# A change to a kernel

A Trainium2 kernel in raw Bass. Each change is traced through the code before it is run; then its result is given, and at the end why.

## The inputs

The reference program's inputs, by name, type and shape:

~~~text
x: float32 [32, 64, 512]
ctx_768: float32 [32, 512, 384]
mask_BxS2_bf1: bool [32, 512]
L0_xattn_Wq: float32 [512, 512]
L0_xattn_Wk: float32 [384, 512]
L0_xattn_Wv: float32 [384, 512]
L0_xattn_Wo: float32 [512, 512]
L0_attn_wq: float32 [512, 512]
L0_attn_wk: float32 [512, 512]
L0_attn_wv: float32 [512, 512]
L0_attn_wo: float32 [512, 512]
L0_ffn_w_router: float32 [512]
L0_ffn_W1: float32 [512, 2048]
L0_ffn_b1: float32 [2048]
L0_ffn_W2: float32 [2048, 512]
L0_ffn_b2: float32 [512]
~~~

## The kernel

This version passes the check below. Parts that the changes do not touch are left out, as marked.

~~~python
from contextlib import ExitStack
import numpy as np
import concourse.bass as bass
from concourse import mybir
F32 = mybir.dt.float32
F32R = mybir.dt.float32r
U8 = mybir.dt.uint8
U32 = mybir.dt.uint32
ALU = mybir.AluOpType
ACT = mybir.ActivationFunctionType
AX_X = mybir.AxisListType.X
P = 128
# ... lines 13 to 25 left out
def perceiver_layer(nc, x, ctxT, mask, wq, wk, wv, wo, aq, ak, av, ao, router, w1, b1, w2, b2,
                    cos_tab, sin_tab, causal, same_in, before_in, fold_in, slot_in, row_in, out):
    B, SQ, D = x.shape
    _, C, SK = ctxT.shape
    HD = D // HEADS
    DT, CT, KT = D // P, C // P, SK // P
    G = B * SQ // P
    BPG = P // SQ
    CH = 4
    NCH = G // CH
# ... lines 36 to 41 left out
    with stack:
# ... lines 43 to 47 left out
        psum = stack.enter_context(nc.psum_tensor("psum", [P, 8, 512], F32))
        bank = [psum[:, i, :] for i in range(8)]
# ... lines 50 to 54 left out
        ident = always("ident", [P, P], F32)
# ... lines 56 to 75 left out
        wq_h, wq_l = m("wq_h", [P, DT, D], F32R), m("wq_l", [P, DT, D], F32R)
        wo_r = m("wo_r", [P, DT, D], F32)
        xn = m("xn", [P, CH, D], F32)
        xnT_h, xnT_l = m("xnT_h", [P, DT, CH * P], F32R), m("xnT_l", [P, DT, CH * P], F32R)
# ... lines 80 to 83 left out
        s_x = [sem(f"p1_x{i}") for i in range(NCH)]
        s_id = sem("p1_id")
        s_eps = sem("p1_eps")
        s_st, s_var, s_sd, s_rs, s_xn = sem("p1_st"), sem("p1_var"), sem("p1_sd"), sem("p1_rs"), sem("p1_xn")
        s_rc = sem("p1_rc")
        s_tr, s_hi, s_lo = sem("p1_tr"), sem("p1_hi"), sem("p1_lo")
        s_q, s_qm, s_qe = sem("p1_q"), sem("p1_qm"), sem("p1_qe")
# ... lines 91 to 174 left out
        def pe_scores(pe, g, q, first, last=False):
# ... lines 176 to 183 left out
            for c in range(2):
                for r in range(4):
                    rows = slice(r * HD, (r + 1) * HD)
# ... lines 187 to 206 left out
        def pe_exchanged_values(pe, g, q, first=False):
# ... lines 208 to 212 left out
        def pe_turn(pe, g, q, r):
# ... lines 214 to 217 left out
            for kt in range(KT):
                ins = pe.transpose(T_bank[:, kt * P:(kt + 1) * P], prob[:, r, kt * P:(kt + 1) * P], ident[:])
# ... lines 220 to 233 left out
        def pe_group(pe, g, q, first=False):
# ... lines 235 to 271 left out
        def act_norm(act, g, q, r):
            s = 4 * (GPT * g + q) + r
            act.wait_ge(s_ri, s + 1)
            act.activation(prob[:, r, :], prob[:, r, :], ACT.Copy, scale=rinv[:, r:r + 1]).then_inc(s_pn, 1)
        def act_turn(act, g, q, r):
# ... lines 277 to 280 left out
            act.activation(PT[:, r, :, :].rearrange("p k n -> p (k n)"), T_bank, ACT.Copy).then_inc(s_Pt, 1)
# ... lines 282 to 284 left out
        def act_outputs(act, g, q, lag, first=False, place=PV_bank):
# ... lines 286 to 289 left out
            act.activation(outputs_part(OT_h, z), place[:, 0:2 * SQ].rearrange("p (c n) -> p c n", c=2),
                           ACT.Copy).then_inc(s_Oh, 1)
        def act_item(act, g, q, m):
            act.wait_ge(s_KV, 4 * (GPT * g + q) + 5 + m)
            act.activation(item_place(q, m), KV_bank[m % 2], ACT.Copy).then_inc(s_Ve, 1)
        def act_group(act, g, q, first=False):
# ... lines 296 to 332 left out
        def dve_max(dve, g, q, r, first=False, last=False):
# ... lines 334 to 346 left out
        def dve_outputs(dve, g, q, lag, place=PV_bank):
            z = (q - lag) % GPT
            dve.wait_ge(s_Oh, GPT * g + q - lag + 1)
            dve.tensor_tensor(outputs_part(OT_l, z), place[:, 0:2 * SQ].rearrange("p (c n) -> p c n", c=2),
                              outputs_part(OT_h, z).bitcast(F32), ALU.subtract).then_inc(s_Ol, 1)
# ... lines 352 to 354 left out
        def dve_blocks(dve, g, q, r, first=False):
# ... lines 356 to 366 left out
        def dve_group(dve, g, q, first=False):
# ... lines 368 to 484 left out
        def pool_ctx(pool, g, b, first):
# ... lines 486 to 494 left out
            pool.tensor_tensor(y[:, 1], ctx_r[:], y[:, 0].bitcast(F32), ALU.subtract).then_inc(s_cx, 1)
# ... lines 496 to 504 left out
            pool.wait_ge(s_mraw[b % BPG], (g + b // BPG) * 16 + 16)
            if not (first and b < 2):
                pool.wait_ge(s_mx, 8 * (n - 1))
            settle(pool)
            pool.tensor_scalar(mbias[:, b % BPG, :], mask8[:, b % BPG, :], -1.0, -BIG, ALU.add, ALU.mult).then_inc(s_mb, 1)
        def pool_split(pool, h, l, r, pieces=range(DT)):
            for k in pieces:
                pool.tensor_scalar(h[:, k], r[:, k], 1.0, None, ALU.mult).then_inc(s3_wp, 1)
        def pool_rest(pool, h, l, r, done):
            pool.wait_ge(s3_wp, done)
            for k in range(DT):
                pool.tensor_tensor(l[:, k], r[:, k], h[:, k].bitcast(F32), ALU.subtract).then_inc(s3_wp, 1)
        def pool_tile(pool, g, first=False, last=False):
            for b in range(1, 2 if last else 3):
                pool_ctx(pool, g, b, first)
                pool_mask(pool, g, b, first)
                pool_q(pool, g, b, first)
        def tiles(eng, tile):
            tile(0, True, False)
            with eng.Fori(1, G - 1) as g:
                tile(g, False, False)
            tile(G - 1, False, True)
        m = Map(nc, ctx_at)
        qw_h = m("aq_h", [P, DT, D], F32R)
        qw_r = Map(nc, m.at)("aq_r", [P, DT, D], F32)
        qw_l = m("aq_l", [P, DT, D], F32R)
        kw_h_at = m.at
        kw_h = m("ak_h", [P, DT, D], F32R)
        kw_r = Map(nc, ctx_end)("ak_r", [P, DT, D], F32)
        rope = m("rope", [P, 2, SQ], F32)
        cmask = m("cmask", [P, 4, SQ], F32)
        masks_end = m.at
        xn3 = m("xn3", [P, D], F32)
        assert m.at <= ctx_end
        m = Map(nc, ctx_end)
        x3a_h, x3a_l = m("x3a_h", [P, 2, DT, P], F32R), m("x3a_l", [P, 2, DT, P], F32R)
        s3_w = [sem(f"p3_w{i}") for i in range(4)]
        s3_c = sem("p3_const")
        s3_wp, s3_wa, s3_wd = sem("p3_wp"), sem("p3_wa"), sem("p3_wd")
        s3_st, s3_ag, s3_mv = sem("p3_st"), sem("p3_ag"), sem("p3_mv")
        s3_sd, s3_rs, s3_cu, s3_xn = sem("p3_sd"), sem("p3_rs"), sem("p3_cu"), sem("p3_xn")
        def sp_start(sp):
            def weights(i, r, w):
                sp.dma_start(r[:], w.rearrange("(t p) n -> p t n", p=P)).then_inc(s_wkv[i], 16)
            def tokens(c):
                sp.dma_start(tok[:, c * CH:(c + 1) * CH, :], xt[:, c * CH:(c + 1) * CH, :]).then_inc(s_x[c], 16)
            for t in range(CH):
                sp.dma_start(tok[:, t, :], xt[:, t, :]).then_inc(s_x0[t], 16)
            for k in range(DT):
                sp.dma_start(wq_r[:, k, :], wq[k * P:(k + 1) * P, :]).then_inc(s_w[k], 16)
            tokens(1)
            weights(0, wk_r, wk)
            weights(1, wv_r, wv)
            tokens(2)
            sp_context(sp, 0, 0, True)
            tokens(3)
            weights(2, wo_r, wo)
            sp_context(sp, 0, 1, True)
        def pool_start(pool):
            pool.memset(ident[:], 0.0).then_inc(s_id, 1)
            pool.memset(epsb[:], LN_EPS).then_inc(s_eps, 1)
            pool.wait_ge(s_id, 1)
            pool.affine_select(out=ident[:], in_=ident[:], compare_op=ALU.not_equal, fill=1.0, base=0,
                               pattern=[[-1, P]], channel_multiplier=1).then_inc(s_id, 1)
            def split(i, r, h, l):
                pool.wait_ge(s_wkv[i], 16)
                pool.tensor_scalar(h[:], r[:], 1.0, None, ALU.mult).then_inc(s_pw, 1)
                pool.wait_ge(s_pw, 2 * i + 1)
                pool.tensor_tensor(l[:], r[:], h[:].bitcast(F32), ALU.subtract).then_inc(s_pw, 1)
                pool.wait_ge(s_pw, 2 * i + 2)
            for k in range(DT):
                pool.wait_ge(s_wh, k + 1)
                pool.tensor_tensor(wq_l[:, k, :], wq_r[:, k, :], wq_h[:, k, :].bitcast(F32),
                                   ALU.subtract).then_inc(s_wl, 1)
                pool.wait_ge(s_wl, k + 1)
            split(0, wk_r, wk_h, wk_l)
            split(1, wv_r, wv_h, wv_l)
            pool_ctx(pool, 0, 0, True)
            pool.wait_ge(s_cx, 2)
            pool_mask(pool, 0, 0, True)
# ... lines 585 to 590 stand in the diff
                dve.wait_ge(s_x[c] if c else s_x0[t], 16)
                dve.bn_stats(stats[:, t, :], tok[:, n, :]).then_inc(s_st, 1)
            def variances(first, last):
                for n in range(first, last):
                    dve.wait_ge(s_st, n + 1)
                    if n >= CH:
                        dve.wait_ge(s_rs, n // CH + 1)
                    dve.bn_aggr(mv[:, n % CH, :], stats[:, n % CH, :]).then_inc(s_var, 1)
            def factors(i, t):
                dve.wait_ge(s_sd, i + 1)
                factor = rstd if i < 2 else bank[0]
                if i >= 2:
                    dve.reciprocal(factor[:, t], rstd[:, t])
                dve.reciprocal(rstd[:, t], rstd[:, t]).then_inc(s_rc, 1)
# ... lines 605 to 612 stand in the diff
            statistics(1)
            variances(0, 2)
            factors(0, slice(0, 2))
# ... lines 616 to 635 stand in the diff
                act.activation(rstd[:, t], mv[:, t, 1], ACT.Sqrt, bias=epsb[:]).then_inc(s_sd, 1)
# ... lines 637 to 654 stand in the diff
                act.activation(wq_h[:, k, :], wq_r[:, k, :], ACT.Copy).then_inc(s_wh, 1)
            act.wait_ge(s_eps, 1)
# ... lines 657 to 670 stand in the diff
                    normalize(c + 2, CH * (c + 1), CH * (c + 2))
                    high(c + 1, 0)
                    high(c + 1, 1)
                for mt in range(DT):
                    act.wait_ge(s_qm, DT * c + mt + 1)
                    act.activation(
                        tok[:, c * CH:(c + 1) * CH, mt * P:(mt + 1) * P],
                        bank[4 + mt][:].rearrange("p (t n) -> p t n", t=CH), ACT.Copy,
                        scale=-SCALE).then_inc(s_qe, 1)
                if c + 1 < NCH:
                    high(c + 1, 2)
                    high(c + 1, 3)
            act.wait_ge(s_qe, DT * NCH)
            act.activation(warms[:, 3:4], epsb[:], ACT.Exp)
# ... lines 685 to 725 stand in the diff
                        for w, y in ((wq_h, xnT_h), (wq_h, xnT_l), (wq_l, xnT_h)):
                            ins = pe.matmul(bank[4 + mt][:], w[:, k, mt * P:(mt + 1) * P], y[:, k, :],
                                            start=(k == 0 and w is wq_h and y is xnT_h),
                                            stop=(k == DT - 1 and w is wq_l))
                        if k == DT - 1:
                            ins.then_inc(s_qm, 1)
                    if c and k < DT - 1:
                        ins.then_inc(s_q, 1)
                    if c == 0 and k == 2:
                        transpose(1, 0)
                    if c + 1 < NCH and k >= (1 if c else 2):
                        transpose(c + 1, k - 1)
                if c + 1 < NCH:
                    transpose(c + 1, DT - 1)
            pe.wait_ge(s_pw, 4)
            pe_item(pe, 0, -1, 0)
            pe_item(pe, 0, -1, 1)
            pe.wait_ge(s_qe, DT * NCH)
        def sp_cross(sp):
            tiles(sp, lambda g, first, last: sp_tile(sp, g, first, last))
            sp.wait_ge(s_cx, 2 * B)
            sp.dma_start(rope[:, 0, :], cos_tab).then_inc(s3_c, 16)
            sp.dma_start(rope[:, 1, :], sin_tab).then_inc(s3_c, 16)
            for i in range(BPG):
                rows = slice(i * SQ, (i + 1) * SQ)
                sp.dma_start(cmask[rows, :, :], causal.rearrange("q (a k) -> q a k", a=1).broadcast_to([SQ, 4, SQ])).then_inc(s3_c, 16)
            sp.wait_ge(s_S, GROUPS)
            sp.dma_start(ow_r[:], ao.rearrange("(t p) n -> p t n", p=P)).then_inc(s3_w[3], 16)
        def pool_cross(pool):
            tiles(pool, lambda g, first, last: pool_tile(pool, g, first, last))
            pool.wait_ge(s3_w[0], 16)
            pool.wait_ge(s_ex4[2], 256 * (G - 1))
            pool_split(pool, qw_h, qw_l, qw_r)
            pool_rest(pool, qw_h, qw_l, qw_r, DT)
            pool.wait_ge(s3_w[1], 16)
            pool.wait_ge(s_ex4[3], 256 * (G - 1))
            pool_split(pool, kw_h, kw_l, kw_r)
            pool.wait_ge(s_KV, ITEMS - 8)
            pool_rest(pool, kw_h, kw_l, kw_r, 3 * DT)
            pool.wait_ge(s3_w[2], 16)
            pool_split(pool, vw_h, vw_l, vw_r)
            pool_rest(pool, vw_h, vw_l, vw_r, 5 * DT)
        def pe_cross(pe):
            def first_tokens():
                pe.wait_ge(s_Pt, 8)
                pe_x(pe, 0, T_bank)
            def tile(g, first, last):
                for q in range(GPT - 1 if last else GPT):
                    if last and q == GPT - 2:
                        pe_last_group(pe, g, q, fill=first_tokens, filled=(s3_xl, 1))
                    elif last:
                        pe_last_group(pe, g, q)
                    else:
                        pe_group(pe, g, q, first)
            pe_item(pe, 0, -1, 2)
            pe_item(pe, 0, -1, 3)
            tiles(pe, tile)
            END = G - 1, GPT - 1
            pe.wait_ge(s_Ve, 2 * GROUPS - 1)
            pe_x(pe, 1, bank[2])
            pe_scores(pe, *END, False)
            pe_values(pe, *END)
            pe.wait_ge(s3_wp, 4 * DT)
            pe.wait_ge(s3_xl, 2)
            project_pair(pe, bank[2], 0, qw_h, qw_l, (0, 1)).then_inc(s3_Q, 1)
            pe_turn(pe, *END, 0)
            pe.wait_ge(s_Ve, 2 * GROUPS)
            project_pair(pe, bank[3], 0, qw_h, qw_l, (2, 3)).then_inc(s3_K, 1)
            pe_turn(pe, *END, 1)
            pe.wait_ge(s3_rq, 2)
            project_pair(pe, bank[2], 0, kw_h, kw_l, (0, 1)).then_inc(s3_Q, 1)
            pe_turn(pe, *END, 2)
            pe.wait_ge(s_mx, SLOTS)
            pe_x(pe, 2, bank[5])
            pe.wait_ge(s3_rk, 2)
            project_pair(pe, bank[3], 0, kw_h, kw_l, (2,))
            pe_turn(pe, *END, 3)
            project_pair(pe, bank[3], 0, kw_h, kw_l, (3,)).then_inc(s3_K, 1)
            pe_x(pe, 3, bank[7])
            pe_values(pe, G, 0, bank[4])
# ... lines 806 to 839 left out
        def dve_cross(dve):
            def first_tokens():
                dve_x(dve, 0, 0, T_bank)
            def tile(g, first, last):
                for q in range(GPT - 1 if last else GPT):
                    fill = None
                    if last and q == 1:
                        fill = lambda: shifts(dve, slice(0, G - 2), 1)
# ... lines 848 to 884 left out
        same, before, fold = m("same", [P, P], F32), m("before", [P, SQ], F32), m("fold", [P, SQ], F32)
# ... lines 886 to 888 left out
        rows_of = m("rows_of", [P, 2 * NCH], U32)
        w_raw, w_slot = m("w_raw", [P, 2 * NCH], F32), m("w_slot", [P, 2 * NCH], F32)
# ... lines 891 to 964 left out
        def pe_x(pe, t, place):
            pe.wait_ge(s3_xn, t + 1)
            for k in range(DT):
                ins = pe.transpose(place[:, k * P:(k + 1) * P], xn3[:, k * P:(k + 1) * P], ident[:])
# ... lines 969 to 976 left out
        def scores_by_batch(pe, ph):
            pair, e = ph // 2 % 2, ph % 2
            for n in range(DT):
                for b in range(BPG):
                    q = slice(b * SQ, (b + 1) * SQ)
# ... lines 982 to 986 left out
        def scores(pe, ph):
            pair, e = ph // 2 % 2, ph % 2
            for n in range(DT):
                for b in range(BPG):
                    q, c = slice(b * SQ, (b + 1) * SQ), (n // 2 * BPG + b) * SQ
# ... lines 992 to 996 left out
        def probabilities(pe, buf, h):
            for r in range(4):
                ins = pe.transpose(bank[h][:, r * P:(r + 1) * P],
                                   sm[:, buf, r, h, :, :].rearrange("p b k -> p (b k)"), ident[:])
            return ins
        def values(pe, buf, first_bank=0):
            for n in range(DT):
                for r in range(4):
                    for b in range(BPG):
                        rows, h = slice(b * SQ, (b + 1) * SQ), n * P + r * HD
# ... lines 1007 to 1010 left out
        def exchanged_values(pe, t, buf):
            pe.wait_ge(s3_pX, 64 * t + 64)
            settle(pe)
            for n in range(DT):
                for r in range(4):
                    for b in range(BPG):
                        rows, h = slice(b * SQ, (b + 1) * SQ), n * P + r * HD
# ... lines 1018 to 1109 left out
        def head_rows(r):
            return slice(r * HD, (r + 1) * HD)
# ... lines 1112 to 1118 left out
        def act_x(act, t, ph, place):
            act.wait_ge(s3_XT, t + 1)
            at_least(act, s3_V, t - 3)
            act.activation(x_part(x3_h, ph), place, ACT.Copy).then_inc(s3_xh, 1)
# ... lines 1123 to 1126 left out
        def act3(act, t, ph):
            par = ph % 2
            copy = lambda o, i: act.activation(o, i, ACT.Copy)
# ... lines 1130 to 1135 left out
            if has(t - 2):
                at_least(act, s3_Wo, t - 3)
                act.wait_ge(s3_PV, t - 1)
                src, high, _ = o_block(par)
                copy(high, src).then_inc(s3_oa, 1)
            if isinstance(t, int) and t == G - 2:
# ... lines 1142 to 1147 left out
                src, high, _ = o_block(1 - par)
                copy(high, src).then_inc(s3_oa, 1)
# ... lines 1150 to 1226 left out
        FIRST, MIDDLE, REST = slice(0, 2 * CH), slice(2 * CH, 3 * CH), slice(3 * CH, G)
        def dve_x(dve, t, ph, place):
            dve.wait_ge(s3_xh, t + 1)
            dve.tensor_tensor(x_part(x3_l, ph), place, x_part(x3_h, ph).bitcast(F32), ALU.subtract).then_inc(s3_xl, 1)
# ... lines 1231 to 1235 left out
        def dve_o(dve, tile, buf, first_bank=0):
            src, high, low = o_block(buf, first_bank)
            dve.wait_ge(s3_oa, tile + 1)
            dve.tensor_tensor(low, src, high.bitcast(F32), ALU.subtract).then_inc(s3_od, 1)
# ... lines 1240 to 1271 left out
        def dve3(dve, t, ph):
# ... lines 1273 to 1281 left out
            if t == 2:
                dve.wait_ge(s3_wa, 1)
                dve.tensor_tensor(ow_l[:], ow_r[:], ow_h[:].bitcast(F32), ALU.subtract).then_inc(s3_wd, 1)
# ... lines 1285 to 1300 left out
            if isinstance(t, int) and t == 1:
                shifts(dve, slice(G - 2, G), 2)
# ... lines 1303 to 1323 left out
        def pool_subtract(pool, t, par):
# ... lines 1325 to 1327 left out
            pool.tensor_tensor(s_, s_, mx3[:].rearrange("p (u a) -> p u a", a=1).broadcast_to([P, HEADS, SQ]),
                               ALU.subtract).then_inc(s3_su, 1)
# ... lines 1330 to 1438 left out
        def split_high(act, n, e):
            act.wait_ge(s5_w[e], 32 * (n // DEEP + 1) if isinstance(n, int) else (n - e) * (32 // DEEP) + 32)
            at_least(act, s5_Y, n - DEEP + 1)
            act.activation(w_h[:, e], w_r[e][:], ACT.Copy).then_inc(s5_wh, 1)
        def split_low(pool, n, e):
            pool.wait_ge(s5_wh, n + 1)
            settle(pool)
            pool.tensor_tensor(w_l[:, e], w_r[e][:], w_h[:, e].bitcast(F32), ALU.subtract).then_inc(s5_wl, 1)
# ... lines 1447 to 1487 left out
        def dve_one_hot(dve, c, tiles):
# ... lines 1489 to 1491 left out
            for t in tiles:
                n = CH * c + t
                dve.tensor_scalar(oh[:, c % 2, t, :], slot_no[:, t % 2, :], r1[:, n:n + 1], r2[:, n:n + 1],
                                  ALU.subtract, ALU.is_equal).then_inc(s4_oh, 1)
        def dve_low(dve, c, h):
            dve.wait_ge(s4_gh, 2 * c + h + 1)
            at = slice((2 * c + h) * P, (2 * c + h + 1) * P)
            dve.tensor_tensor(xs_l[:, :, at], bank4(c, 1 + h).rearrange("p (k n) -> p k n", k=DT),
                              xs_h[:, :, at].bitcast(F32), ALU.subtract).then_inc(s4_gl, 1)
# ... lines 1501 to 1505 left out
        def act_high(act, c, h):
            act.wait_ge(s4_G, 2 * c + h + 1)
            at = slice((2 * c + h) * P, (2 * c + h + 1) * P)
            act.activation(xs_h[:, :, at], bank4(c, 1 + h).rearrange("p (k n) -> p k n", k=DT),
                           ACT.Copy).then_inc(s4_gh, 1)
# ... lines 1511 to 1522 left out
        def pe_gather(pe, c, h):
# ... lines 1524 to 1527 left out
            for k in range(DT):
                for e in range(2):
                    mine = slice(e * BPG * KEEP, (e + 1) * BPG * KEEP)
# ... lines 1531 to 1546 left out
        PAR = LAST % 2
        first_hidden = bank[4]
        def hidden_part(pe, place, e, cols):
            there = slice(cols.start % (4 * P), cols.start % (4 * P) + cols.stop - cols.start)
            for k in range(DT):
                for i, (w, y) in enumerate(((w_h, xs_h), (w_l, xs_h), (w_h, xs_l))):
                    ins = pe.matmul(place[:, there], w[:, e, 0, k * P:(k + 1) * P], y[:, k, cols],
                                    start=(k == 0 and i == 0), stop=(k == DT - 1 and i == PRODUCTS - 1))
            return ins
        def pe_end(pe):
# ... lines 1557 to 1579 left out
            hidden_part(pe, first_hidden, 0, slice(0, 2 * P))
# ... lines 1581 to 1588 left out
        def act_end(act):
            copy = lambda o, i: act.activation(o, i, ACT.Copy)
# ... lines 1591 to 1602 left out
            src, high, _ = o_block(1 - PAR)
            copy(high, src).then_inc(s3_oa, 1)
# ... lines 1605 to 1613 left out
            src, high, _ = o_block(PAR)
            copy(high, src).then_inc(s3_oa, 1)
# ... lines 1616 to 1651 left out
        with nc.Block() as block:
            @block.sync
            def _(sp):
# ... lines 1655 to 1680 left out
                sp.wait_ge(s4_G, 2 * NCH // SC)
# ... lines 1682 to 1732 left out
            def _(dve):
# ... lines 1734 to 1749 left out
                def split(f, n, e, q):
# ... lines 1751 to 1756 left out
                    high, low = high_low(f, e, q)
                    dve.tensor_copy(high, hid[:, e, :]).then_inc(s5_gh, 1)
                    dve.wait_ge(s5_gh, n + 1)
                    dve.tensor_tensor(low, hid[:, e, :], high.bitcast(F32), ALU.subtract).then_inc(s5_gl, 1)
# ... lines 1761 to 1779 left out
            def _(act):
# ... lines 1781 to 1794 left out
                between = {0: deviations, 1: rest,
                           3: lambda: (act_high(act, 2, 0), act_high(act, 2, 1)),
                           FF - 3: lambda: weights(slice(0, 6), 3),
                           FF - 1: lambda: (act_high(act, 3, 0), act_high(act, 3, 1)),
                           FF + 2: lambda: weights(slice(6, 8), 4)}
# ... lines 1800 to 1811 left out
            def _(pe):
# ... lines 1813 to 1822 left out
                def hidden(n, e, q):
                    pe.wait_ge(s5_wl, n + 1)
                    at_least(pe, s5_g, n - 1)
                    hidden_part(pe, h_bank[e % 2], e, slice(q * 4 * P, (q + 1) * 4 * P)).then_inc(s5_H, 1)
                def last_outputs(n, q):
                    for k, t in STAGES:
                        f = FF - STAGED + k
                        e = f % DEEP
                        high, low = high_low(f, e, q)
                        if t == 0:
                            pe.wait_ge(s5_gl, n - STAGED + 2 + k)
                        for i, (h, w) in enumerate(((high, w_h), (high, w_l), (low, w_h))):
# ... lines 1835 to 1838 left out
                def step(f, n, e, q):
                    if isinstance(f, int) and f == 0:
                        if q == 0:
                            pe.wait_ge(s4_gl, 2 * NCH // SC)
                            hidden_part(pe, first_hidden, 0, slice(2 * P, 4 * P)).then_inc(s5_H, 1)
                        else:
                            pe.wait_ge(s4_gl, 2 * NCH)
# ... lines 1846 to 1917 left out
~~~

## The check

Each version is built for the chip and then run in the instruction-level simulator with its race detector on. The run must end, and the outputs must be finite and agree with the reference within bounds. A version can fail by a data race, a semaphore race, a deadlock, NaN or inf, wrong values, a read of memory that it has not written, or a refusal by the build. The simulator fills memory that was never written with NaN and refuses most reads of bytes that still belong to an earlier tile.

## Change 1, to the kernel above

~~~diff
--- before.py
+++ after.py
@@ -585,6 +585,13 @@
             split(2, wo_r, wo_h, wo_l)
             pool.wait_ge(s_qe, DT)
             pool_q(pool, 0, 0, True)
+        TWO = 2 * P
+        def two_tiles(h):
+            return slice(h * TWO, (h + 1) * TWO)
+        def turned_half(h, k):
+            return bank[2 * h + k % 2][:, k // 2 * TWO:(k // 2 + 1) * TWO]
+        def of_chunk(c, k):
+            return DT * (c + 1) + k + 1
         def dve_start(dve):
             def statistics(n):
                 c, t = n // CH, n % CH
@@ -605,8 +612,12 @@
                 dve.wait_ge(s_rc, i + 1)
                 dve.scalar_tensor_tensor(out=shift[:, t], in0=mv[:, t, 0], scalar=-1.0, in1=factor[:, t],
                                          op0=ALU.mult, op1=ALU.mult).then_inc(s_rs, 1)
+            def low_half(h, k):
+                dve.wait_ge(s_hi, DT * h + k + 1)
+                dve.tensor_tensor(xnT_l[:, k, two_tiles(h)], turned_half(h, k),
+                                  xnT_h[:, k, two_tiles(h)].bitcast(F32), ALU.subtract).then_inc(s_lo, 1)
             def low(c, k):
-                dve.wait_ge(s_hi, DT * c + k + 1)
+                dve.wait_ge(s_hi, of_chunk(c, k))
                 dve.tensor_tensor(xnT_l[:, k, :], bank[k][:], xnT_h[:, k, :].bitcast(F32),
                                   ALU.subtract).then_inc(s_lo, 1)
             statistics(0)
@@ -616,20 +627,32 @@
             statistics(2)
             statistics(3)
             variances(2, 4)
+            low_half(0, 0)
             factors(1, slice(2, 4))
+            for k in range(1, DT):
+                low_half(0, k)
             for c in range(NCH):
-                low(c, 0)
-                if c >= 1:
+                if c == 0:
+                    statistics(CH)
+                    statistics(CH + 1)
+                    low_half(1, 0)
+                    low_half(1, 1)
+                    statistics(CH + 2)
+                    statistics(CH + 3)
+                    variances(CH, 2 * CH)
+                    low_half(1, 2)
+                    factors(2, slice(0, CH))
+                    low_half(1, 3)
+                else:
+                    low(c, 0)
                     low(c, 1)
-                if c + 1 < NCH:
-                    for n in range(CH * (c + 1), CH * (c + 2)):
-                        statistics(n)
-                    variances(CH * (c + 1), CH * (c + 2))
-                    if c == 0:
-                        low(c, 1)
-                    factors(c + 2, slice(0, CH))
-                low(c, 2)
-                low(c, 3)
+                    if c + 1 < NCH:
+                        for n in range(CH * (c + 1), CH * (c + 2)):
+                            statistics(n)
+                        variances(CH * (c + 1), CH * (c + 2))
+                        factors(c + 2, slice(0, CH))
+                    low(c, 2)
+                    low(c, 3)
         def act_start(act):
             def deviation(i, last, t):
                 act.wait_ge(s_var, last)
@@ -637,18 +660,22 @@
             def normalize(i, first, last):
                 act.wait_ge(s_rs, i + 1)
                 if first >= CH:
-                    act.wait_ge(s_tr, DT * (first // CH))
+                    act.wait_ge(s_tr, of_chunk(first // CH - 1, DT - 1))
                 for n in range(first, last):
                     t = n % CH
                     act.activation(xn[:, t, :], tok[:, n, :], ACT.Identity, bias=shift[:, t:t + 1],
                                    scale=rstd[:, t:t + 1]).then_inc(s_xn, 1)
+            def high_half(h, k):
+                act.wait_ge(s_tr, DT * (h + 1))
+                if k >= 2:
+                    act.wait_ge(s_lo, DT * h + k - 1)
+                act.activation(xnT_h[:, k, two_tiles(h)], turned_half(h, k), ACT.Copy).then_inc(s_hi, 1)
             def high(c, k):
-                act.wait_ge(s_tr, DT * c + k + 1)
-                if c >= 1:
-                    if k < DT - 1:
-                        act.wait_ge(s_q, (DT - 1) * (c - 1) + k + 1)
-                    else:
-                        act.wait_ge(s_qm, DT * c)
+                act.wait_ge(s_tr, of_chunk(c, k))
+                if k < DT - 1:
+                    act.wait_ge(s_q, (DT - 1) * (c - 1) + k + 1)
+                else:
+                    act.wait_ge(s_qm, DT * c)
                 act.activation(xnT_h[:, k, :], bank[k][:], ACT.Copy).then_inc(s_hi, 1)
             def weight(k):
                 act.wait_ge(s_w[k], 16)
@@ -657,14 +684,19 @@
             act.activation(warm, epsb[:], ACT.Sqrt, bias=epsb[:])
             deviation(0, 2, slice(0, 2))
             normalize(0, 0, 2)
+            high_half(0, 0)
             deviation(1, 4, slice(2, 4))
             weight(0)
-            normalize(1, 2, 4)
+            high_half(0, 1)
+            normalize(1, 2, 3)
             weight(1)
+            normalize(1, 3, 4)
+            high_half(0, 2)
+            weight(2)
+            high_half(0, 3)
+            weight(3)
             for k in range(DT):
-                high(0, k)
-            weight(2)
-            weight(3)
+                high_half(1, k)
             for c in range(NCH):
                 if c + 1 < NCH:
                     deviation(c + 2, CH * (c + 2), slice(0, CH))
@@ -685,41 +717,49 @@
         def pe_start(pe):
             def transpose(c, k):
                 pe.wait_ge(s_xn, CH * (c + 1))
-                if c >= 1:
-                    pe.wait_ge(s_lo, DT * (c - 1) + k + 1)
+                pe.wait_ge(s_lo, of_chunk(c - 1, k if c > 1 else DT - 1))
                 for t in range(CH):
                     ins = pe.transpose(bank[k][:, t * P:(t + 1) * P], xn[:, t, k * P:(k + 1) * P], ident[:])
                 ins.then_inc(s_tr, 1)
-            def first_products(k):
+            def first_products(h, k):
+                cols = two_tiles(h)
                 pe.wait_ge(s_wh, k + 1)
-                pe.wait_ge(s_hi, k + 1)
+                pe.wait_ge(s_hi, DT * h + k + 1)
                 for mt in range(DT):
-                    pe.matmul(bank[4 + mt][:], wq_h[:, k, mt * P:(mt + 1) * P], xnT_h[:, k, :],
+                    pe.matmul(bank[4 + mt][:, cols], wq_h[:, k, mt * P:(mt + 1) * P], xnT_h[:, k, cols],
                               start=(k == 0), stop=False)
-                pe.wait_ge(s_lo, k + 1)
+                pe.wait_ge(s_lo, DT * h + k + 1)
                 for mt in range(DT):
-                    pe.matmul(bank[4 + mt][:], wq_h[:, k, mt * P:(mt + 1) * P], xnT_l[:, k, :], start=False, stop=False)
+                    pe.matmul(bank[4 + mt][:, cols], wq_h[:, k, mt * P:(mt + 1) * P], xnT_l[:, k, cols],
+                              start=False, stop=False)
                 pe.wait_ge(s_wl, k + 1)
                 for mt in range(DT):
-                    ins = pe.matmul(bank[4 + mt][:], wq_l[:, k, mt * P:(mt + 1) * P], xnT_h[:, k, :],
+                    ins = pe.matmul(bank[4 + mt][:, cols], wq_l[:, k, mt * P:(mt + 1) * P], xnT_h[:, k, cols],
                                     start=False, stop=(k == DT - 1))
-                    if k == DT - 1:
+                    if h == 1 and k == DT - 1:
                         ins.then_inc(s_qm, 1)
-                if k < DT - 1:
+                if h == 1 and k < DT - 1:
                     ins.then_inc(s_q, 1)
+            def first_transposes(h):
+                for t in (2 * h, 2 * h + 1):
+                    pe.wait_ge(s_xn, t + 1)
+                    for k in range(DT):
+                        ins = pe.transpose(turned_half(h, k)[:, t % 2 * P:(t % 2 + 1) * P],
+                                           xn[:, t, k * P:(k + 1) * P], ident[:])
+                        if t % 2:
+                            ins.then_inc(s_tr, 1)
             pe.wait_ge(s_id, 2)
-            for t in range(CH):
-                pe.wait_ge(s_xn, t + 1)
-                for k in range(DT):
-                    ins = pe.transpose(bank[k][:, t * P:(t + 1) * P], xn[:, t, k * P:(k + 1) * P], ident[:])
-                    if t == CH - 1:
-                        ins.then_inc(s_tr, 1)
+            first_transposes(0)
+            for k in range(DT):
+                first_products(0, k)
+                if k == 1:
+                    first_transposes(1)
             for c in range(NCH):
                 for k in range(DT):
                     if c == 0:
-                        first_products(k)
+                        first_products(1, k)
                     else:
-                        pe.wait_ge(s_lo, DT * c + k + 1)
+                        pe.wait_ge(s_lo, of_chunk(c, k))
                     for mt in range(DT) if c else ():
                         if k == 0:
                             pe.wait_ge(s_qe, DT * (c - 1) + mt + 1)
~~~

### Trace

1. The hunks in order.
   - Names are added: `TWO` = 256 columns, `two_tiles(h)`, `turned_half(h, k)` (bank 2h + k%2, column half k//2) and `of_chunk(c, k)` = 4(c+1)+k+1.
   - DVE gets `low_half`, and `low` waits at the new count. It touches `s_hi`, `s_lo`, `xnT_l` and banks 0 to 3.
   - The DVE schedule for chunk 0 is rewritten around `statistics`, `variances` and `factors`.
   - ACT gets `high_half`. `normalize` and `high` wait at new `s_tr` counts, and the start order changes.
   - PE's `transpose` waits at a new `s_lo` count, and `first_products` and new `first_transposes` work on tile pairs. They touch `s_tr`, `s_q`, `s_qm`, and banks 0 to 3 and 4 to 7.

2. Counts first. `CH` is 4; the four weight pieces and the banks `4 + mt` give DT = 4. Chunk 0 now makes eight increments on each of `s_tr`, `s_hi` and `s_lo`; later chunks make four.
   - Chunk 1's k-th increment is 8+k+1, and `of_chunk(1, k)` = 9+k.
   - Chunk 3, k=3: 8+2·4+4 = 20 = `of_chunk(3, 3)`.
   - `normalize` at first=4 waits for `of_chunk(0, 3)` = 8, which is all of chunk 0; at first=8 it waits for 12.
   - `transpose(2, k)` waits for `of_chunk(1, k)` = 9+k, which is `low(1, k)`.

   All the increments of one semaphore come from one engine in a fixed order: `s_tr` from PE, `s_hi` from ACT, `s_lo` from DVE. The counts agree.

3. Transposes of half 0. Tiles 0 and 1 go to banks 0 and 1: k=0 and k=2 share bank 0, k=1 and k=3 share bank 1. The increments sit on `if t % 2`, so four come with tile 1. Could ACT read bank 0 while PE still writes its other half? `high_half` waits `s_tr >= DT * (h + 1)`, which is 4 and is raised by the last transpose of the half. The Trainium skill's TensorE page has matmuls complete in program order, so PE has left both banks. Half 1 goes to banks 2 and 3, with the wait at 8.

4. Do ACT and DVE meet in one shared bank? The PSUM page makes even two reads of one bank by two engines an error.
   - `high_half(0, 0)` reads bank 0; `low_half(0, 0)` starts at `s_hi` 1.
   - `high_half(0, 1)` reads bank 1, so it may overlap that.
   - `high_half(0, 2)` returns to bank 0 after `s_lo >= 1`, and `high_half(0, 3)` to bank 1 after `s_lo >= 2`.
   - For half 1 the waits are 5 and 6, the completions of `low_half(1, 0)` and `low_half(1, 1)`.

   DVE trails ACT by `s_hi` 4h+k+1. No pair overlaps.

5. `factors(2, ...)` writes `bank[0][:, 0:4]` through `factor`. Is bank 0 free then? The earlier readers there are `high_half(0, 0)`, `high_half(0, 2)` and the matching `low_half` calls. DVE has waited `s_hi` 3 and issued its own reads earlier; the `s_sd >= 3` it waits on follows `high_half(1, 3)`, which itself waited `s_lo` 6, so those reads are complete. The next writer is `transpose(1, 0)`. It waits `s_xn` 8, and `normalize(2, 4, 8)` waits `s_rs` 3, which the shift reading that bank raises. Bank 0 is held on both sides.

6. Accumulation in banks 4 to 7. `first_products(0, k)` runs k=0..3 on columns 0:256, then `first_products(1, 0)` starts with `start=(k == 0)` on columns 256:512 of the same bank. That start clears the written-bits of the whole 2 KiB bank. Is the half-0 group still open? The plain loop `for k in range(DT): first_products(0, k)` ends before the `c` loop, and only `first_transposes(1)`, into banks 2 and 3, comes between. The group is finished, and the start clears bits, not data. A swapped interleaving would have lost sums; this order does not.

7. ACT evacuates bank 4+mt after `s_qm` mt+1. That is raised only with `if h == 1 and k == DT - 1`, on the last product of that bank, four times in all. `s_q` rises three times, at h=1. `high(1, 0)` overwrites `xnT_h[:, 0, :]` after `s_q` 1; both halves' products at k=0 precede that increment in PE order, and those products waited for the lows that read `xnT_h`. `low(1, 0)` waits `s_hi` 9, so its overwrite of `xnT_l` follows too. `high(1, 3)` waits `s_qm` 4.

8. Deadlock walk, opening.
   - ACT: deviation 0, normalize tiles 0 and 1, `high_half(0, 0)`, deviation 1.
   - PE supplies `s_tr` 4 from `s_xn` 2.
   - DVE issues `variances(2, 4)` before `low_half(0, 0)`, so deviation 1 has its `s_var` 4, and `factors(1)` follows with `s_sd` 2.
   - ACT issues `weight(0)`, `high_half(0, 1)`, tile 2, `weight(1)`, tile 3.
   - PE completes `first_products(0, 0)` and `(0, 1)` with `s_wh` 2, `s_lo` 2 and Pool's `s_wl` 2, then the half-1 transposes at `s_xn` 4.
   - ACT's `high_half(0, 2)`, `weight(2)`, `high_half(0, 3)`, `weight(3)` need only `s_lo` 1 and 2.

   Nothing circular appears here.

9. Deadlock walk, the turn into chunk 1. DVE's `factors(2)` precedes `low_half(1, 3)` and needs `s_sd` 3. ACT reaches `deviation(2, 8, ...)` after `high_half(1, 3)`, which needs `s_lo` 6, already issued ahead on DVE. `variances(4, 8)` comes before `low_half(1, 2)`, so `s_var` 8 needs only lows through (1, 1) and token DMAs. `low_half(1, 3)` then makes `s_lo` 8. PE at c=0, k=2 meets `transpose(1, 0)`, which needs `s_xn` 8 and `s_lo` 8; neither needs `first_products(1, 3)`. `high(1, 0)` and `high(1, 1)` get `s_tr` 9 and 10 from k=2, before ACT's wait for `s_qm`. The order resolves.

10. Reused small buffers. `statistics(4)` overwrites `stats[:, 0]` after `factors(1)`, whose `s_sd` 2 follows `s_var` 4. `variances(4, 8)` waits `s_rs` 2, past all readers of `mv`. `deviation(2)` rewrites `rstd` after its wait for `s_var` 8, which DVE raises after `low_half(1, 0)` has waited for `s_hi` 5, an ACT increment issued behind `normalize(1, 3, 4)`. `xn` slots 0 to 3 are rewritten after `s_tr` 8.

11. Operands: `low_half` has one PSUM and one SBUF input, which is legal for DVE. Each product is 256 fp32 columns inside one bank. `xnT` halves are written in full before the full-width reads of chunk 1 replace them. Whether left-out lines wait on `s_tr`, `s_hi` or `s_lo`, or rebind one of the new names, is not printed.

12. No fault was found. The riskiest new access is the half-1 start in banks 4 to 7 beside finished half-0 sums, closed by the complete loop `first_products(0, k)` before it; next comes the DVE write to bank 0, closed by the `s_xn` wait in `transpose`. The forecast is that the version should pass.

Verdict before the run: it passes the check (chance of passing: 90 in 100).

### Result

The version passed the check. It also gave the right result on a Trainium2 chip.

## Why change 1 passed

A near version failed with a data race:

~~~text
PsumBankConflict: PSUM bank conflict (core 0): PE WRITE(psum) and the earlier Activation READ(psum) both use PSUM bank 2, partitions 0-31, and nothing orders them: the earlier instruction is Activation instruction #12 and engine PE is only synchronized with Activation instructions through #10.
Prior Instruction I-3154 : ACT Activation wait:S[p1_tr]>=3 out=[dt.float32r@xnT_h_76_set+1024:[[2048, 128], [1, 256]]] in=[dt.float32@psum_set+1024:[[4096, 128], [1, 256]], 0, 1, 0] func=ActivationFunctionType.Copy  update:S[p1_hi]++1
[cut]
~~~

From that version to this one (the hunks that bear on the fault; one other is left out):

~~~diff
--- before.py
+++ after.py
@@ -589,4 +589,6 @@
         def two_tiles(h):
             return slice(h * TWO, (h + 1) * TWO)
+        def turned_half(h, k):
+            return bank[2 * h + k % 2][:, k // 2 * TWO:(k // 2 + 1) * TWO]
         def of_chunk(c, k):
             return DT * (c + 1) + k + 1
@@ -613,5 +615,5 @@
             def low_half(h, k):
                 dve.wait_ge(s_hi, DT * h + k + 1)
-                dve.tensor_tensor(xnT_l[:, k, two_tiles(h)], bank[k][:, two_tiles(h)],
+                dve.tensor_tensor(xnT_l[:, k, two_tiles(h)], turned_half(h, k),
                                   xnT_h[:, k, two_tiles(h)].bitcast(F32), ALU.subtract).then_inc(s_lo, 1)
             def low(c, k):
@@ -660,6 +667,8 @@
                                    scale=rstd[:, t:t + 1]).then_inc(s_xn, 1)
             def high_half(h, k):
-                act.wait_ge(s_tr, DT * h + k + 1)
-                act.activation(xnT_h[:, k, two_tiles(h)], bank[k][:, two_tiles(h)], ACT.Copy).then_inc(s_hi, 1)
+                act.wait_ge(s_tr, DT * (h + 1))
+                if k >= 2:
+                    act.wait_ge(s_lo, DT * h + k - 1)
+                act.activation(xnT_h[:, k, two_tiles(h)], turned_half(h, k), ACT.Copy).then_inc(s_hi, 1)
             def high(c, k):
                 act.wait_ge(s_tr, of_chunk(c, k))
@@ -709,5 +718,5 @@
             def transpose(c, k):
                 pe.wait_ge(s_xn, CH * (c + 1))
-                pe.wait_ge(s_lo, of_chunk(c - 1, k))
+                pe.wait_ge(s_lo, of_chunk(c - 1, k if c > 1 else DT - 1))
                 for t in range(CH):
                     ins = pe.transpose(bank[k][:, t * P:(t + 1) * P], xn[:, t, k * P:(k + 1) * P], ident[:])
@@ -736,5 +745,6 @@
                     pe.wait_ge(s_xn, t + 1)
                     for k in range(DT):
-                        ins = pe.transpose(bank[k][:, t * P:(t + 1) * P], xn[:, t, k * P:(k + 1) * P], ident[:])
+                        ins = pe.transpose(turned_half(h, k)[:, t % 2 * P:(t % 2 + 1) * P],
+                                           xn[:, t, k * P:(k + 1) * P], ident[:])
                         if t % 2:
                             ins.then_inc(s_tr, 1)
~~~

The easiest break was a PSUM bank shared by PE and ACT. `first_transposes(1)` sits after `first_products(0, 1)`, which proves only `s_hi` 2, so PE may write the second tile pair while ACT still reads `high_half(0, 2)` or `high_half(0, 3)`. The line that keeps this right is `return bank[2 * h + k % 2][:, k // 2 * TWO:(k // 2 + 1) * TWO]`: half 0 lives in banks 0 and 1, half 1 in banks 2 and 3.

The near version kept `bank[k][:, two_tiles(h)]`, so both halves of k=2 shared bank 2. Its message shows ACT reading at `psum_set+1024` after `p1_tr` 3, which is `high_half(0, 2)`. The PE write is not named; likely it is the k=2 transpose of tile 2. The "#10" likely is `weight(1)`, reached through `s_wh` 2. Different columns did not help: the message and the Trainium skill's PSUM page both judge by bank and partitions.

Sharing a bank between k and k+2 made two changed waits necessary: `act.wait_ge(s_tr, DT * (h + 1))` holds ACT until PE has left both banks of the half, and `act.wait_ge(s_lo, DT * h + k - 1)` holds ACT behind DVE's read. The third, `k if c > 1 else DT - 1`, holds chunk 1's transposes until `s_lo` 8; the old counts 5 to 8 already covered the last `high_half` and `low_half` reads of each bank in the new layout.

The trace in hindsight. The forecast was right. Steps 3 and 4 decided it, but step 3 tested PE against ACT only within one half; the near version's pair, `first_transposes(1)` against `high_half(0, 2)`, is closed only by its remark that half 1 goes to banks 2 and 3. Step 12 ranked the accumulation start as riskiest instead.

Step 7, "four times in all" and "rises three times": these counts hold for chunk 0 only; the printed loop raises `s_qm` and `s_q` again in later chunks.

Step 8, "need only `s_lo` 1 and 2": those calls also wait for `s_tr` 4 and for `s_w[2]` and `s_w[3]` at 16, all met.

Step 9, "needs only lows through (1, 1) and token DMAs": `variances` also waits for `s_rs` 2, raised earlier.

Step 11, "full-width reads of chunk 1 replace them": chunk 1's full-width writes replace them.

The pass settles step 11's doubt about left-out lines for this check.

To carry over. When a PSUM tile is split into column halves so that TensorE fills one half while ScalarE reads the other, check that the halves lie in different banks, or that a wait orders them. Then recheck every ScalarE and VectorE read, and every later overwrite, of the banks that the new layout shares.
